# Conditioned bidirectional decay mixing with top-k routed feed-forward network

A Trainium2 kernel in Tile, and a series of changes to it. Each change is traced through the code, then its result is given.

For each batch the kernel transposes `f` on `PE`, takes exponentials on `A`, runs forward and backward decay scans on `V`, and stores the gated ratio to `yscr`. It then ranks tokens by a router score, gathers the top 512 rows, and runs a two-layer feed-forward on them with fp16 high and low halves before scattering the rows to `out`. Batch 0 goes through `first_cond` under `tc.manual_schedule()`, where each engine keeps code order and the stages of neighbouring tiles are interleaved. The mixing and ranking of batch b+1 are generator steps placed between the matmul slots of batch b. Tile pools hand out slots at first write, and generated semaphores order the reads and writes of each tile.

## The inputs

The reference program's inputs, by name, type and shape:

~~~text
x: float32 [4, 1024, 1024]
fside_BxSxS_0: float32 [4, 1024, 1024]
cond_512: float32 [4, 256]
L0_cond_w: float32 [1024]
L0_cond_u: float32 [1024]
L0_ffn_w_r: float32 [1024]
L0_ffn_b_r: float32 []
L0_ffn_w1: float32 [1024, 4096]
L0_ffn_b1: float32 [4096]
L0_ffn_w2: float32 [4096, 1024]
L0_ffn_b2: float32 [1024]
~~~

## The kernel

This version passes the check below.

~~~python
from contextlib import ExitStack
from itertools import chain
import numpy as np
import concourse.bass as bass
import concourse.tile as tile
from concourse import bass_isa, mybir
from concourse.masks import make_identity
from concourse._compat import with_exitstack
F32 = mybir.dt.float32
F16 = mybir.dt.float16
BF16 = mybir.dt.bfloat16
I32 = mybir.dt.int32
AF = mybir.ActivationFunctionType
ALU = mybir.AluOpType
AX = mybir.AxisListType
PSUM = bass.MemoryType.PSUM
DRAM = bass.MemoryType.DRAM
B, T, C, F, TD = 4, 1024, 1024, 4096, 256
K = T // 2
P = 128
NT = T // P
NC = C // P
NF = F // P
NS = K // P
G = 2
FG = NF // G
E30 = float(np.exp(np.float32(30.0)))
@with_exitstack
def adaln_ffn(ctx, tc, x, f, cond, cw, cu, w_r, b_r, w1, b1, w2, b2, out):
    nc = tc.nc
    V, A, PE, PL, SP = nc.vector, nc.scalar, nc.tensor, nc.gpsimd, nc.sync
    const = ctx.enter_context(tc.tile_pool(name="const", bufs=1))
    sm = ctx.enter_context(tc.tile_pool(name="sm", bufs=2))
    dram = ctx.enter_context(tc.tile_pool(name="dram", bufs=1, space=DRAM))
    wpool = ctx.enter_context(tc.tile_pool(name="wpool", bufs=4))
    rawp = ctx.enter_context(tc.tile_pool(name="rawp", bufs=3))
    first = ExitStack()
    pp1 = first.enter_context(tc.tile_pool(name="pp1", bufs=1))
    pp2 = first.enter_context(tc.tile_pool(name="pp2", bufs=2))
    pq = first.enter_context(tc.tile_pool(name="pq", bufs=1, space=PSUM))
    x_rows = x.rearrange("b t c -> (b t) c")
    out_rows = out.rearrange("b t c -> (b t) c")
    yscr = [dram.tile([T, C], F32, name=f"yscr{b}") for b in range(B)]
    w1s = [dram.tile([P, 4096], F16, name=f"w1s{i}") for i in range(16)]
    w2s = [dram.tile([P, 4096], F16, name=f"w2s{i}") for i in range(16)]
    ident = const.tile([P, P], F32, name="ident")
    make_identity(nc, ident)
    ones = const.tile([P, P], F32, name="ones")
    PL.memset(ones, 1.0)
    iota = const.tile([P, K], F16, name="iota")
    PL.iota(iota, pattern=[[1, K]], base=0, channel_multiplier=0, allow_small_or_imprecise_dtypes=True)
    tok = const.tile([P, NT], F16, name="tok")
    PL.iota(tok, pattern=[[P, NT]], base=0, channel_multiplier=1, allow_small_or_imprecise_dtypes=True)
    above = const.tile([P, P], F32, name="above")
    PL.affine_select(above, ones, pattern=[[1, P]], compare_op=ALU.is_gt, fill=0.0, base=0, channel_multiplier=-1)
    one = const.tile([P, 1], F16, name="one")
    PL.memset(one, 1.0)
    ngd = const.tile([P, 2], F32, name="ngd")
    PL.memset(ngd[:, 0:1], -1e-8)
    PL.memset(ngd[:, 1:2], 1e-8)
    junk_a = const.tile([P, T], BF16, name="junk_a")
    junk_v = const.tile([P, T], BF16, name="junk_v")
    cols = const.tile([P, NF + 2 * NC], F32, name="cols")
    b1c = cols[:, 0:NF]
    wc = cols[:, NF : NF + NC]
    uc = cols[:, NF + NC : NF + 2 * NC]
    small = pp1.tile([NF + 2 * NC, P], F32, name="small")
    cnd = pp1.tile([P, B, TD], F32, name="cnd")
    wr_b = const.tile([P, C], F32, name="wr_b")
    b2_b = const.tile([P, C], F32, name="b2_b")
    br_b = const.tile([P, 1], F32, name="br_b")
    def small_inputs():
        A.dma_start(out=small[0:NF, :], in_=b1.rearrange("(a p) -> a p", p=P))
        A.dma_start(out=small[NF : NF + NC, :], in_=cw.rearrange("(a p) -> a p", p=P))
        A.dma_start(out=small[NF + NC : NF + 2 * NC, :], in_=cu.rearrange("(a p) -> a p", p=P))
        A.dma_start(out=cnd, in_=cond.rearrange("(o b) t -> o b t", o=1).to_broadcast([P, B, TD]))
        A.dma_start(out=wr_b, in_=w_r.rearrange("(o c) -> o c", o=1).to_broadcast([P, C]))
        A.dma_start(out=b2_b, in_=b2.rearrange("(o c) -> o c", o=1).to_broadcast([P, C]))
        A.dma_start(out=br_b, in_=b_r.rearrange("(o c) -> o c", o=1).to_broadcast([P, 1]))
        psm = pq.tile([P, NF + 2 * NC], F32, name="psm", tag="num")
        PE.transpose(psm, small, ident[0 : NF + 2 * NC, 0 : NF + 2 * NC])
        V.tensor_copy(cols, psm)
    def step(gen):
        return next(gen, "end") if gen is not None else "end"
    def pow2_scale(dst, src, name):
        t = sm.tile([P, 1], I32, name=f"pw_t{name}", tag="pw_t")
        e = sm.tile([P, 2], I32, name=f"pw_e{name}", tag="pw_e")
        V.tensor_scalar(t, src.bitcast(I32), 23, None, ALU.logical_shift_right)
        V.tensor_scalar(t, t, 1, None, ALU.add)
        V.tensor_scalar(t, t, 1, None, ALU.logical_shift_right)
        V.tensor_scalar(e[:, 0:1], t, -1, 205, ALU.mult, ALU.add)
        V.tensor_scalar(e[:, 1:2], t, 49, None, ALU.add)
        V.tensor_scalar(dst.bitcast(I32), e, 23, None, ALU.logical_shift_left)
    def sum_all(dst, src, pool=None, tag="pm"):
        r = sm.tile([P, 1], F32, name="sa_r")
        V.tensor_reduce(r, src, AX.X, ALU.add)
        ps = (pool or pm).tile([P, 1], F32, name="sa_ps", tag=tag)
        PE.matmul(ps, ones, r, start=True, stop=True)
        V.tensor_copy(dst, ps)
    dec = const.tile([P, B, NC], F32, name="dec")
    ngc = const.tile([P, B], F32, name="ngc")
    b1n = const.tile([P, 1], F32, name="b1n")
    def decays():
        csum = const.tile([P, B], F32, name="csum")
        V.tensor_reduce(csum, cnd, AX.X, ALU.add)
        tf = const.tile([P, B], F32, name="tf")
        A.activation(tf, csum, AF.Tanh, scale=0.5)
        V.tensor_scalar(tf, tf, 0.5, 0.5, ALU.mult, ALU.add)
        dsc = const.tile([P, B], F32, name="dsc")
        V.tensor_scalar(dsc, tf, 0.5, 0.5, ALU.mult, ALU.add)
        V.tensor_scalar(ngc, tf, -0.1, -0.4, ALU.mult, ALU.add)
        dw = const.tile([P, NC], F32, name="dw")
        A.activation(dw, wc, AF.Exp)
        A.activation(dw, dw, AF.Exp, scale=-1.0)
        for b in range(B):
            V.tensor_scalar(dec[:, b, :], dw, dsc[:, b : b + 1], None, ALU.mult)
        b1s = sm.tile([P, 1], F32, name="b1s", bufs=1)
        A.activation(junk_a[:, 0:NF], b1c, AF.Square, accum_out=b1s)
        sum_all(b1n, b1s, pq, "num")
    w1r = w1.rearrange("(kc p) (i c) -> i p kc c", p=P, c=2 * P)
    w2r = w2.rearrange("(i a p) (h c) -> h i p a c", p=P, a=4, h=2)
    frob = [[const.tile([P, 1], F32, name=f"frob{k}{g}") for g in range(G)] for k in range(2)]
    wsc = [[const.tile([P, 2], F32, name=f"wsc{k}{g}") for g in range(G)] for k in range(2)]
    NCH = 16 // G
    def wload(k, i, name):
        raw = rawp.tile([P, 2048], F32, name=f"{name}{k}_{i}", tag="raw")
        if k == 0:
            SP.dma_start(out=raw.rearrange("p (a c) -> p a c", a=8), in_=w1r[i])
        else:
            SP.dma_start(out=raw.rearrange("p (a c) -> p a c", a=4), in_=w2r[i % 2, i // 2])
        return raw
    def weight_stats(k, g, pool=None, tag="pm"):
        st = const.tile([P, NCH], F32, name=f"st{k}{g}")
        raws = [wload(k, g * NCH, "raws")]
        for i in range(NCH):
            yield
            if i + 1 < NCH:
                raws.append(wload(k, g * NCH + i + 1, "raws"))
            A.activation(raws[i], raws[i], AF.Square, accum_out=st[:, i : i + 1])
        yield
        sum_all(frob[k][g], st, pool, tag)
        pow2_scale(wsc[k][g], frob[k][g], f"w{k}{g}")
    state = [dict() for _ in range(B)]
    def cond_tile(b, ct):
        st = state[b]
        if ct == 0:
            st["scp"] = sm.tile([P, NT, NC], F32, name="scp")
            st["sqp"] = sm.tile([P, NC], F32, name="sqp")
        cs = slice(ct * P, (ct + 1) * P)
        d = dec[:, b, ct : ct + 1]
        db_ = d.to_broadcast([P, T])
        v = {}
        def load():
            v["fk"] = cp2.tile([P, NT, P], F32, name="fk", tag="fk")
            SP.dma_start(out=v["fk"], in_=f[b].rearrange("(n p) c -> p n c", p=P)[:, :, cs])
            v["xs"] = cp2.tile([P, NT, P], F32, name="xs", bufs=3)
            SP.dma_start(out=v["xs"], in_=x[b].rearrange("(n p) c -> p n c", p=P)[:, :, cs])
        def s0():
            v["kps"] = kps = pc.tile([P, T], F32, name="kps", tag="pc")
            for n in range(NT):
                PE.transpose(kps[:, n * P : (n + 1) * P], v["fk"][:, n, :], ident)
            v["ek"] = cp1.tile([P, T], F32, name="ek")
            A.activation(v["ek"], kps, AF.Exp)
            v["eu"] = cp1.tile([P, T], F32, name="eu")
            A.activation(v["eu"], kps, AF.Exp, bias=uc[:, ct : ct + 1])
        def s1():
            v["ekv"] = cp1.tile([P, T], F32, name="ekv")
            V.scalar_tensor_tensor(v["ekv"], v["ek"], E30, v["kps"], ALU.min, ALU.mult)
            v["euv"] = cp1.tile([P, T], F32, name="euv")
            V.scalar_tensor_tensor(v["euv"], v["eu"], E30, v["kps"], ALU.min, ALU.mult)
            V.tensor_scalar(v["ek"], v["ek"], E30, None, ALU.min)
            SP.dma_start(out=out[b].rearrange("(n p) c -> p n c", p=P)[:, :, cs], in_=v["xs"])
        def scan2(fw, bw, src):
            v[fw] = cp1.tile([P, T], F32, name=fw)
            V.tensor_tensor_scan(v[fw], db_, v[src], 0.0, ALU.mult, ALU.add)
            v[bw] = cp1.tile([P, T + 1], F32, name=bw)
            PL.memset(v[bw][:, T : T + 1], 0.0)
            V.tensor_tensor_scan(v[bw][:, 0:T][:, ::-1], db_, v[src][:, ::-1], 0.0, ALU.mult, ALU.add)
        def s2():
            scan2("df", "bb", "ek")
        def s3():
            scan2("nf", "nb", "ekv")
        def s4():
            df = v["df"]
            V.scalar_tensor_tensor(df, v["bb"][:, 1 : T + 1], d, df, ALU.mult, ALU.add)
            V.scalar_tensor_tensor(df, v["eu"], E30, df, ALU.min, ALU.add)
            V.tensor_scalar(df, df, 1e-8, None, ALU.max)
            v["r0"] = r0 = cp1.tile([P, T], F32, name="r0")
            A.preload_act_table_set("natural_log_exp_and_others")
            A.activation(r0, df, AF.Ln)
            A.activation(r0, r0, AF.Exp, scale=-1.0)
        def s4b():
            nf = v["nf"]
            V.scalar_tensor_tensor(nf, v["nb"][:, 1 : T + 1], d, nf, ALU.mult, ALU.add)
            V.tensor_tensor(nf, nf, v["euv"], ALU.add)
        def s5():
            df, nf, r0 = v["df"], v["nf"], v["r0"]
            V.tensor_tensor(df, df, r0, ALU.mult)
            V.scalar_tensor_tensor(nf, nf, ngc[:, b : b + 1], r0, ALU.mult, ALU.mult)
            V.scalar_tensor_tensor(nf, df, 2.0, nf, ALU.subtract, ALU.mult)
        def s6():
            v["qps"] = qps = pc.tile([P, NT, P], F32, name="qps", tag="pc")
            for n in range(NT):
                PE.transpose(qps[:, n, :], v["nf"][:, n * P : (n + 1) * P], ident)
            v["y"] = cp1.tile([P, NT, P], F32, name="y")
            A.activation(v["y"], v["xs"], AF.Tanh, scale=0.5)
        def s7():
            y = v["y"]
            V.scalar_tensor_tensor(y, y, 1.0, v["qps"], ALU.add, ALU.mult)
            for n in range(NT):
                V.scalar_tensor_tensor(
                    junk_v[:, n * P : (n + 1) * P], y[:, n, :], 1.0, wr_b[:, cs], ALU.mult, ALU.mult,
                    accum_out=st["scp"][:, n, ct : ct + 1],
                )
            A.activation(junk_a[:, 0:T], y.rearrange("p n c -> p (n c)"), AF.Square, accum_out=st["sqp"][:, ct : ct + 1])
        def s8():
            SP.dma_start(out=yscr[b].rearrange("(n p) c -> p n c", p=P)[:, :, cs], in_=v["y"])
        v.update(load=load, s0=s0, s1=s1, s2=s2, s3=s3, s4=s4, s4b=s4b, s5=s5, s6=s6, s7=s7, s8=s8)
        return v
    def cond_steps(b):
        tiles = [cond_tile(b, ct) for ct in range(NC)]
        tiles[0]["load"]()
        tiles[0]["s0"]()
        for i in range(NC + 1):
            t = tiles[i] if i < NC else None
            p = tiles[i - 1] if i else None
            if t:
                if i + 1 < NC:
                    tiles[i + 1]["load"]()
                t["s1"]()
                yield
            if p:
                p["s6"]()
            if t:
                t["s2"]()
                yield
                t["s4"]()
                yield
                t["s3"]()
                yield
            if p:
                p["s7"]()
            if t:
                t["s4b"]()
            yield
            if p:
                p["s8"]()
            if t:
                if i + 1 < NC:
                    tiles[i + 1]["s0"]()
                t["s5"]()
                yield
    def first_tile(ct):
        b = 0
        st = state[0]
        cs = slice(ct * P, (ct + 1) * P)
        d = dec[:, 0, ct : ct + 1]
        db_ = d.to_broadcast([P, T])
        v = {}
        def load():
            v["fk"] = pp2.tile([P, NT, P], F32, name="fk0")
            SP.dma_start(out=v["fk"], in_=f[b].rearrange("(n p) c -> p n c", p=P)[:, :, cs])
            v["xs"] = pp2.tile([P, NT, P], F32, name="xs0", bufs=3)
            SP.dma_start(out=v["xs"], in_=x[b].rearrange("(n p) c -> p n c", p=P)[:, :, cs])
        def s0():
            v["kps"] = kps = pq.tile([P, T], F32, name="kps0")
            for n in range(NT):
                PE.transpose(kps[:, n * P : (n + 1) * P], v["fk"][:, n, :], ident)
            v["ek"] = pp2.tile([P, T], F32, name="ek0")
            A.activation(v["ek"], kps, AF.Exp)
            v["eu"] = pp2.tile([P, T], F32, name="eu0")
            A.activation(v["eu"], kps, AF.Exp, bias=uc[:, ct : ct + 1])
            PL.tensor_scalar(v["ek"], v["ek"], E30, None, ALU.min)
            PL.tensor_scalar(v["eu"], v["eu"], E30, None, ALU.min)
            v["y"] = pp2.tile([P, NT, P], F32, name="y0", bufs=4)
            A.activation(v["y"], v["xs"], AF.Tanh, scale=0.5)
        def scan2(fw, bw, src):
            v[fw] = pp2.tile([P, T], F32, name=fw + "0")
            V.tensor_tensor_scan(v[fw], db_, v[src], 0.0, ALU.mult, ALU.add)
            v[bw] = pp2.tile([P, T + 1], F32, name=bw + "0")
            V.memset(v[bw][:, T : T + 1], 0.0)
            V.tensor_tensor_scan(v[bw][:, 0:T][:, ::-1], db_, v[src][:, ::-1], 0.0, ALU.mult, ALU.add)
        def sums(name, fw, bw, last):
            v[name] = ps = pq.tile([P, NT, P], F32, name=name, bufs=2 if name == "den" else 1)
            for n in range(NT):
                sl = slice(n * P, (n + 1) * P)
                PE.matmul(ps[:, n, :], v[fw][:, sl], ident, start=True, stop=False)
                PE.matmul(ps[:, n, :], v[bw][:, n * P + 1 : (n + 1) * P + 1], v["dg"], start=False, stop=False)
                PE.matmul(ps[:, n, :], v[last][:, sl], ident, start=False, stop=True)
        def s1():
            v["ekv"] = pp1.tile([P, T], F32, name="ekv0")
            V.tensor_tensor(v["ekv"], v["ek"], v["kps"], ALU.mult)
            v["euv"] = pp2.tile([P, T], F32, name="euv0")
            V.tensor_tensor(v["euv"], v["eu"], v["kps"], ALU.mult)
            SP.dma_start(out=out[b].rearrange("(n p) c -> p n c", p=P)[:, :, cs], in_=v["xs"])
        def s2():
            v["dg"] = dg = pp2.tile([P, P], F32, name="dg0")
            V.tensor_scalar(dg, ident, d, None, ALU.mult)
            scan2("df", "bb", "ek")
            scan2("nf", "nb", "ekv")
            sums("den", "df", "bb", "eu")
        def s2b():
            sums("num", "nf", "nb", "euv")
        def s3():
            v["r0"] = r0 = pp1.tile([P, NT, P], F32, name="r00")
            A.preload_act_table_set("natural_log_exp_and_others")
            A.activation(r0, v["den"], AF.Relu, bias=ngd[:, 0:1])
            A.activation(r0, r0, AF.Ln, bias=ngd[:, 1:2])
            A.activation(r0, r0, AF.Exp, scale=-1.0)
        def s4():
            r0 = v["r0"]
            v["e"] = e = pp1.tile([P, NT, P], F32, name="e0")
            V.scalar_tensor_tensor(e, v["den"], 1e-8, r0, ALU.max, ALU.mult)
        def s4b():
            r0, y, e = v["r0"], v["y"], v["e"]
            V.scalar_tensor_tensor(r0, v["num"], ngc[:, b : b + 1], r0, ALU.mult, ALU.mult)
            V.scalar_tensor_tensor(e, e, 2.0, r0, ALU.subtract, ALU.mult)
            V.scalar_tensor_tensor(y, y, 1.0, e, ALU.add, ALU.mult)
            SP.dma_start(out=yscr[b].rearrange("(n p) c -> p n c", p=P)[:, :, cs], in_=y)
        def s5():
            y = v["y"]
            for n in range(NT):
                V.scalar_tensor_tensor(
                    junk_v[:, n * P : (n + 1) * P], y[:, n, :], 1.0, wr_b[:, cs], ALU.mult, ALU.mult,
                    accum_out=st["scp"][:, n, ct : ct + 1],
                )
            A.activation(junk_a[:, 0:T], y.rearrange("p n c -> p (n c)"), AF.Square, accum_out=st["sqp"][:, ct : ct + 1])
        v.update(load=load, s0=s0, s1=s1, s2=s2, s2b=s2b, s3=s3, s4=s4, s4b=s4b, s5=s5)
        return v
    def first_cond(extra):
        st = state[0]
        st["scp"] = sm.tile([P, NT, NC], F32, name="scp")
        st["sqp"] = sm.tile([P, NC], F32, name="sqp")
        tiles = [first_tile(ct) for ct in range(NC)]
        tiles[0]["load"]()
        small_inputs()
        tiles[1]["load"]()
        tiles[0]["s0"]()
        decays()
        step(extra)
        for i in range(NC):
            if i + 2 < NC:
                tiles[i + 2]["load"]()
            tiles[i]["s1"]()
            if i:
                tiles[i - 1]["s3"]()
            if i + 1 < NC:
                tiles[i + 1]["s0"]()
            if i:
                tiles[i - 1]["s2b"]()
            step(extra)
            tiles[i]["s2"]()
            if i:
                tiles[i - 1]["s4"]()
            if i > 1:
                tiles[i - 2]["s5"]()
            if i:
                tiles[i - 1]["s4b"]()
        step(extra)
        tiles[-1]["s3"]()
        tiles[-1]["s2b"]()
        tiles[-2]["s5"]()
        tiles[-1]["s4"]()
        tiles[-1]["s4b"]()
        tiles[-1]["s5"]()
    def topk_steps(b):
        st = state[b]
        sc = sm.tile([P, NT], F32, name="sc")
        V.tensor_reduce(sc, st["scp"], AX.X, ALU.add)
        V.tensor_scalar(sc, sc, br_b, None, ALU.add)
        m = sm.tile([P, 1], F32, name="m")
        V.tensor_reduce(m, st["sqp"], AX.X, ALU.add)
        st["ma"] = ma = sm.tile([P, 1], F32, name="ma")
        PL.partition_all_reduce(ma, m, P, bass_isa.ReduceOp.max)
        sps = pc.tile([P, T], F32, name="sps", tag="pc")
        for n in range(NT):
            PE.transpose(sps[:, n * P : (n + 1) * P], sc[:, n : n + 1].to_broadcast([P, P]), ident)
        st["ysc"] = ysc = sm.tile([P, 2], F32, name="ysc")
        pow2_scale(ysc, ma, f"y{b}")
        row = cp1.tile([P, T], F32, name="row", tag="euv")
        A.activation(row[:, 0 : T // 2], sps[:, 0 : T // 2], AF.Copy)
        V.tensor_copy(row[:, T // 2 : T], sps[:, T // 2 : T])
        yield
        rk = pm.tile([P, NT], F32, name="rk", tag="pm")
        for n in range(NT):
            s = sc[:, n : n + 1]
            lo, hi = n * P, (n + 1) * P
            bt = cp2.tile([P, T + P], F16, name="bt")
            V.tensor_scalar(bt[:, 0:hi], row[:, 0:hi], s, None, ALU.is_lt)
            if hi < T:
                V.tensor_scalar(bt[:, hi:T], row[:, hi:T], s, None, ALU.is_le)
            V.scalar_tensor_tensor(bt[:, T : T + P], row[:, lo:hi], s, above, ALU.is_equal, ALU.mult)
            for i in range(NT):
                PE.matmul(rk[:, i : i + 1], bt[:, i * P : (i + 1) * P], one, start=(n == 0 and i == 0), stop=False)
            PE.matmul(rk[:, n : n + 1], bt[:, T : T + P], one, start=False, stop=(n == NT - 1))
            if n % 4 == 3:
                yield
        rank = sm.tile([P, NT], F32, name="rank")
        V.tensor_copy(rank, rk)
        ips = pm.tile([P, NS], F32, name="ips", tag="pm")
        for n in range(NT):
            hot = cp2.tile([P, K], F16, name="hot")
            V.tensor_scalar(hot, iota, rank[:, n : n + 1], None, ALU.is_equal)
            for s in range(NS):
                PE.matmul(
                    ips[:, s : s + 1], hot[:, s * P : (s + 1) * P], tok[:, n : n + 1],
                    start=(n == 0 and s == 0), stop=(n == NT - 1 and s == NS - 1),
                )
        st["idx"] = idx = sm.tile([P, NS], I32, name="idx")
        V.tensor_copy(idx, ips)
        st["idg"] = idg = sm.tile([P, NS], I32, name="idg", bufs=3)
        V.tensor_scalar(idg, ips, float(b * T), None, ALU.add)
        ysel = [None] * NS
        def gather(s):
            if b == 0:
                ysel[s] = ffn.tile([P, C], F32, name=f"ysel{s}", tag=f"xb{s}")
            else:
                ysel[s] = cp2.tile([P, C], F32, name=f"ysel{s}", tag="fk")
            PL.indirect_dma_start(
                out=ysel[s], out_offset=None, in_=yscr[b],
                in_offset=bass.IndirectOffsetOnAxis(ap=idx[:, s : s + 1], axis=0),
                bounds_check=T - 1, oob_is_err=False,
            )
        ahead = NS if b == 0 else 2
        for s in range(ahead):
            gather(s)
        yield
        yield
        st["xT"] = xT = ffn.tile([P, NC, 2, K], F16, name="xT")
        for s in range(NS):
            for h in range(2):
                ps = pm.tile([P, 4, P], F32, name="xps", tag="pm")
                for k in range(4):
                    kc = h * 4 + k
                    PE.transpose(ps[:, k, :], ysel[s][:, kc * P : (kc + 1) * P], ident)
                hi = xT[:, h * 4 : h * 4 + 4, 0, s * P : (s + 1) * P]
                lo = xT[:, h * 4 : h * 4 + 4, 1, s * P : (s + 1) * P]
                A.activation(hi, ps, AF.Copy, scale=st["ysc"][:, 0:1])
                V.scalar_tensor_tensor(lo, ps, st["ysc"][:, 0:1], hi, ALU.mult, ALU.subtract)
            if s + ahead < NS:
                gather(s + ahead)
            yield
    def base_load(b):
        st = state[b]
        st["xb"] = []
        for s in range(NS):
            t = ffn.tile([P, C], F32, name=f"xb{s}")
            PL.indirect_dma_start(
                out=t, out_offset=None, in_=x_rows,
                in_offset=bass.IndirectOffsetOnAxis(ap=st["idg"][:, s : s + 1], axis=0),
                bounds_check=B * T - 1, oob_is_err=False,
            )
            st["xb"].append(t)
    def base_bias(b, s):
        t = state[b]["xb"][s]
        V.tensor_tensor(t, t, b2_b, ALU.add)
    def h_scale(b, g):
        st = state[b]
        hb = sm.tile([P, 1], F32, name="hb")
        V.tensor_scalar(hb, st["ma"], frob[0][g], b1n, ALU.mult, ALU.add)
        V.tensor_scalar(hb, hb, 2.0, None, ALU.mult)
        hsc = sm.tile([P, 2], F32, name="hsc", bufs=3)
        pow2_scale(hsc, hb, f"h{b}{g}")
        iv1 = sm.tile([P, 1], F32, name="iv1", bufs=3)
        V.tensor_tensor(iv1, st["ysc"][:, 1:2], wsc[0][g][:, 1:2], ALU.mult)
        st["hsc"], st["iv1"] = hsc, iv1
    order = []
    for g in range(G):
        order += [(0, g * NCH + i) for i in range(NCH)]
        order += [(1, (g * NCH // 2 + i) * 2 + h) for h in range(2) for i in range(NCH // 2)]
    NO = len(order)
    wt_of = {}
    def fetch(n):
        if n >= NO * B or n in wt_of:
            return
        b, (k, i) = n // NO, order[n % NO]
        if b == 0:
            wt_of[n] = [wload(k, i, "raw"), None]
        else:
            wt = wpool.tile([P, 2, 2048], F16, name=f"w{k}_{i}", tag="w")
            SP.dma_start(out=wt.rearrange("p a c -> p (a c)"), in_=(w1s, w2s)[k][i])
            wt_of[n] = [None, wt]
    def convert(n, part):
        if n >= NO:
            return
        k, i = order[n]
        g = i // NCH
        if part == 0:
            wt_of[n][1] = wpool.tile([P, 2, 2048], F16, name=f"w{k}_{i}", tag="w")
        raw, wt = wt_of[n]
        sl = slice(part * 1024, part * 1024 + 1024)
        s = wsc[k][g][:, 0:1]
        A.activation(wt[:, 0, sl], raw[:, sl], AF.Copy, scale=s)
        V.scalar_tensor_tensor(wt[:, 1, sl], raw[:, sl], s, wt[:, 0, sl], ALU.mult, ALU.subtract)
    def store(n):
        if 0 <= n < NO:
            k, i = order[n]
            SP.dma_start(out=(w1s, w2s)[k][i], in_=wt_of[n][1].rearrange("p a c -> p (a c)"))
    def l1_slot(b, g, n, j, fl):
        st = state[b]
        fc = g * FG + fl
        wt = wt_of[n][1].rearrange("p l (k c) -> p l k c", k=8)
        xT, hsc, iv1 = st["xT"], st["hsc"], st["iv1"]
        ps = pm.tile([P, K], F32, name="l1", tag="pm")
        js = slice(j * P, (j + 1) * P)
        for kc in range(NC):
            PE.matmul(ps, wt[:, 0, kc, js], xT[:, kc, 0, :], start=(kc == 0), stop=False)
            PE.matmul(ps, wt[:, 0, kc, js], xT[:, kc, 1, :], start=False, stop=False)
            PE.matmul(ps, wt[:, 1, kc, js], xT[:, kc, 0, :], start=False, stop=(kc == NC - 1))
        ht = ffn.tile([P, 2, K], F16, name=f"h{fl}")
        st["hs"].append(ht)
        h32 = h32p.tile([P, K], F32, name="h32")
        def act():
            A.activation(h32, ps, AF.Gelu_apprx_tanh, bias=b1c[:, fc : fc + 1], scale=iv1)
            A.activation(ht[:, 0, :], h32, AF.Copy, scale=hsc[:, 0:1])
        def dve():
            V.scalar_tensor_tensor(ht[:, 1, :], h32, hsc[:, 0:1], ht[:, 0, :], ALU.mult, ALU.subtract)
        return act, dve
    def l2_slot(b, g, n, i, half, j):
        st = state[b]
        hs = st["hs"]
        wt = wt_of[n][1].rearrange("p l (a c) -> p l a c", a=4)
        last_i = i == NCH // 2 - 1
        for s in (2 * j, 2 * j + 1):
            if i == 0:
                st["acc"][s] = pm.tile([P, 512], F32, name="acc", tag="pm")
            acc = st["acc"][s]
            ss = slice(s * P, (s + 1) * P)
            for a in range(4):
                ht = hs[4 * i + a]
                PE.matmul(acc, ht[:, 0, ss], wt[:, 0, a, :], start=(i == 0 and a == 0), stop=False)
                PE.matmul(acc, ht[:, 0, ss], wt[:, 1, a, :], start=False, stop=False)
                PE.matmul(acc, ht[:, 1, ss], wt[:, 0, a, :], start=False, stop=(last_i and a == 3))
        if not last_i:
            return None
        iv2, hsl = st["iv2"], slice(half * 512, (half + 1) * 512)
        pairs = [(st["xb"][s], st["acc"][s]) for s in (2 * j, 2 * j + 1)]
        def fin():
            for xb, acc in pairs:
                V.scalar_tensor_tensor(xb[:, hsl], acc, iv2, xb[:, hsl], ALU.mult, ALU.add)
        return fin
    def scatter(b, s):
        st = state[b]
        PL.indirect_dma_start(
            out=out_rows, out_offset=bass.IndirectOffsetOnAxis(ap=st["idg"][:, s : s + 1], axis=0),
            in_=st["xb"][s], in_offset=None, bounds_check=B * T - 1, oob_is_err=False,
        )
    stats = weight_stats(0, 0, pq, "kps0")
    with tc.manual_schedule():
        first_cond(stats)
        while step(stats) != "end":
            pass
        first.close()
        pc = ctx.enter_context(tc.tile_pool(name="pc", bufs=1, space=PSUM))
        pm = ctx.enter_context(tc.tile_pool(name="pm", bufs=6, space=PSUM))
        ffn = ctx.enter_context(tc.tile_pool(name="ffn", bufs=1))
        h32p = ctx.enter_context(tc.tile_pool(name="h32p", bufs=2))
        cp1 = ctx.enter_context(tc.tile_pool(name="cp1", bufs=1))
        cp2 = ctx.enter_context(tc.tile_pool(name="cp2", bufs=2))
        fetch(0)
        fetch(1)
        stats = weight_stats(1, 0)
        step(stats)
        for n, _ in enumerate(topk_steps(0)):
            if n == 0:
                h_scale(0, 0)
            if n == 3:
                for p in range(2):
                    convert(0, p)
    tc.no_sync_barrier()
    later = []
    for b in range(B):
        st = state[b]
        st["acc"] = [None] * NS
        base_load(b)
        nxt = chain(cond_steps(b + 1), topk_steps(b + 1)) if b + 1 < B else None
        s = 0
        for g in range(G):
            st["hs"] = []
            work = [("l1", i, j, 0) for i in range(NCH) for j in range(2)]
            work += [("l2", i, j, h) for h in range(2) for i in range(NCH // 2) for j in range(2)]
            for kind, i, j, half in work:
                n = b * NO + s // 2
                if j == 0:
                    fetch(n + 2)
                    if n + 3 >= NO:
                        fetch(n + 3)
                if kind == "l2" and i == 0 and half == 0 and j == 0:
                    st["iv2"] = sm.tile([P, 1], F32, name="iv2")
                    V.tensor_tensor(st["iv2"], st["hsc"][:, 1:2], wsc[1][g][:, 1:2], ALU.mult)
                acts, dves = [q for q in later if q[0] == "a"], [q for q in later if q[0] == "v"]
                fins = [q for q in later if q[0] == "f"]
                later = []
                for q in acts + fins:
                    q[1]()
                if kind == "l1":
                    act, dve = l1_slot(b, g, n, j, 2 * i + j)
                    later += [("a", act), ("v", dve)]
                else:
                    fin = l2_slot(b, g, n, i, half, j)
                    if fin:
                        later.append(("f", fin))
                if n + 1 < NO:
                    convert(n + 1, j)
                if b == 0:
                    if j == 1:
                        store(n)
                    if s in (15, 31):
                        stats = weight_stats(*((0, 1) if s == 15 else (1, 1)))
                        step(stats)
                    elif s % 3 != 2:
                        step(stats)
                if nxt is not None:
                    step(nxt)
                for q in dves:
                    q[1]()
                if 4 <= s < 4 + NS:
                    base_bias(b, s - 4)
                if s == 30:
                    h_scale(b, 1)
                if s == 63 and b + 1 < B:
                    while step(nxt) != "end":
                        pass
                    h_scale(b + 1, 0)
                s += 1
        for q in later:
            q[1]()
        later = []
        for q in range(NS):
            scatter(b, q)
_INS = [
    'x', 'fside_BxSxS_0', 'cond_512', 'L0_cond_w', 'L0_cond_u', 'L0_ffn_w_r', 'L0_ffn_b_r',
    'L0_ffn_w1', 'L0_ffn_b1', 'L0_ffn_w2', 'L0_ffn_b2',
]
_OUTS = [((4, 1024, 1024), 'float32')]
def kernel(**inputs):
    import numpy as _np
    import concourse.bacc as _bacc
    import concourse.tile as _tile
    from concourse import mybir as _mybir
    from concourse.bass_utils import run_bass_kernel_spmd as _run
    nc = _bacc.Bacc("TRN2", target_bir_lowering=False, num_devices=1)
    arrays, args = {}, []
    for name in _INS:
        a = _np.ascontiguousarray(inputs[name])
        if a.ndim == 0:
            a = a.reshape(1)
        arrays[f"in_{name}_dram"] = a
        args.append(nc.dram_tensor(f"in_{name}_dram", a.shape, _mybir.dt.from_np(a.dtype), kind="ExternalInput").ap())
    for i, (shape, dtype) in enumerate(_OUTS):
        dt = _mybir.dt.from_np(_np.dtype(dtype))
        args.append(nc.dram_tensor(f"out_{i}_dram", shape, dt, kind="ExternalOutput").ap())
    with _tile.TileContext(nc) as tc:
        adaln_ffn(tc, *args)
    r = _run(nc, [arrays], core_ids=[0])
    got = tuple(r.results[0][f"out_{i}_dram"] for i in range(len(_OUTS)))
    return got[0]
~~~

## The check

Each version is built for the chip and then run in the instruction-level simulator with its race detector on. The run must end, and the outputs must be finite and agree with the reference within bounds. A version can fail by a data race (a PSUM bank conflict among them), a semaphore race, a deadlock, NaN or inf, wrong values, a read of memory that it has not written, or a refusal by the build. The simulator fills memory that was never written with NaN and refuses most reads of bytes that still belong to an earlier tile. Tile gives a tile its slot at its first write; tiles of one tag take their slots in the order in which the code first writes them, while other ready work may be reordered; a deadlock over slots is found when the kernel is built.

## Change 1, to the kernel above

~~~diff
--- before.py
+++ after.py
@@ -272,13 +272,13 @@
             A.activation(v["eu"], kps, AF.Exp, bias=uc[:, ct : ct + 1])
             PL.tensor_scalar(v["ek"], v["ek"], E30, None, ALU.min)
             PL.tensor_scalar(v["eu"], v["eu"], E30, None, ALU.min)
-            v["y"] = pp2.tile([P, NT, P], F32, name="y0", bufs=4)
+            v["y"] = pp2.tile([P, NT, P], F32, name="y0", bufs=3)
             A.activation(v["y"], v["xs"], AF.Tanh, scale=0.5)
         def scan2(fw, bw, src):
             v[fw] = pp2.tile([P, T], F32, name=fw + "0")
             V.tensor_tensor_scan(v[fw], db_, v[src], 0.0, ALU.mult, ALU.add)
             v[bw] = pp2.tile([P, T + 1], F32, name=bw + "0")
-            V.memset(v[bw][:, T : T + 1], 0.0)
+            PL.memset(v[bw][:, T : T + 1], 0.0)
             V.tensor_tensor_scan(v[bw][:, 0:T][:, ::-1], db_, v[src][:, ::-1], 0.0, ALU.mult, ALU.add)
         def sums(name, fw, bw, last):
             v[name] = ps = pq.tile([P, NT, P], F32, name=name, bufs=2 if name == "den" else 1)
@@ -299,7 +299,6 @@
             scan2("df", "bb", "ek")
             scan2("nf", "nb", "ekv")
             sums("den", "df", "bb", "eu")
-        def s2b():
             sums("num", "nf", "nb", "euv")
         def s3():
             v["r0"] = r0 = pp1.tile([P, NT, P], F32, name="r00")
@@ -308,24 +307,20 @@
             A.activation(r0, r0, AF.Ln, bias=ngd[:, 1:2])
             A.activation(r0, r0, AF.Exp, scale=-1.0)
         def s4():
-            r0 = v["r0"]
+            r0, y = v["r0"], v["y"]
             v["e"] = e = pp1.tile([P, NT, P], F32, name="e0")
             V.scalar_tensor_tensor(e, v["den"], 1e-8, r0, ALU.max, ALU.mult)
-        def s4b():
-            r0, y, e = v["r0"], v["y"], v["e"]
             V.scalar_tensor_tensor(r0, v["num"], ngc[:, b : b + 1], r0, ALU.mult, ALU.mult)
             V.scalar_tensor_tensor(e, e, 2.0, r0, ALU.subtract, ALU.mult)
             V.scalar_tensor_tensor(y, y, 1.0, e, ALU.add, ALU.mult)
             SP.dma_start(out=yscr[b].rearrange("(n p) c -> p n c", p=P)[:, :, cs], in_=y)
-        def s5():
-            y = v["y"]
             for n in range(NT):
                 V.scalar_tensor_tensor(
                     junk_v[:, n * P : (n + 1) * P], y[:, n, :], 1.0, wr_b[:, cs], ALU.mult, ALU.mult,
                     accum_out=st["scp"][:, n, ct : ct + 1],
                 )
             A.activation(junk_a[:, 0:T], y.rearrange("p n c -> p (n c)"), AF.Square, accum_out=st["sqp"][:, ct : ct + 1])
-        v.update(load=load, s0=s0, s1=s1, s2=s2, s2b=s2b, s3=s3, s4=s4, s4b=s4b, s5=s5)
+        v.update(load=load, s0=s0, s1=s1, s2=s2, s3=s3, s4=s4)
         return v
     def first_cond(extra):
         st = state[0]
@@ -346,23 +341,13 @@
                 tiles[i - 1]["s3"]()
             if i + 1 < NC:
                 tiles[i + 1]["s0"]()
-            if i:
-                tiles[i - 1]["s2b"]()
             step(extra)
             tiles[i]["s2"]()
             if i:
                 tiles[i - 1]["s4"]()
-            if i > 1:
-                tiles[i - 2]["s5"]()
-            if i:
-                tiles[i - 1]["s4b"]()
         step(extra)
         tiles[-1]["s3"]()
-        tiles[-1]["s2b"]()
-        tiles[-2]["s5"]()
         tiles[-1]["s4"]()
-        tiles[-1]["s4b"]()
-        tiles[-1]["s5"]()
     def topk_steps(b):
         st = state[b]
         sc = sm.tile([P, NT], F32, name="sc")
~~~

The change gives `y0` three buffers, moves a `memset` to `PL`, and folds `s2b` into `s2`, and `s4b` and `s5` into `s4`. Two things are to be checked: whether `s4` of one tile can finish reading the single `num` slot without waiting on the next tile's `s2`, and whether the `y0` slot that `s0` takes has had all its readers issued earlier.

Iteration i issues `s2` of tile i and then `s4` of tile i-1. The matmuls of `sums("num", "nf", "nb", "euv")` hold `PE` until `V` has read tile i-1's `num` in `s4`, since `num` has one slot. Ahead of that read, `V` has from `s2` only the `dg` product and four scans over `ek` and `ekv`. None of these reads `num`, and `df0`, `bb0`, `nf0` and `nb0` have two buffers, so their slots need only the sums of tile i-2. The `PL` memsets stand behind the clamps of `s0`, whose transposes `PE` has ahead of `s2`. The inputs that `s4` takes from tile i-1 come from its own `s0`, sums and `s3`, all issued before. `V` therefore reaches the read while `PE` is held, and the slot comes free.

At iteration i the `Tanh` of `s0` takes the `y0` slot of tile i-2, because three tiles can be live. The products, the `yscr` store and the `Square` of tile i-2 all stand in its `s4`, issued in iteration i-1. Tile 3, at i = 2, follows the `s4` of tile 0, issued at i = 1. The `num` slot is released by `V`, which does not wait on the held matmuls, and the `y0` slot by work already queued ahead.

Verdict: it passes the check.

Result: the version passed the check.

## Change 2, to the kernel above

~~~diff
--- before.py
+++ after.py
@@ -381,6 +381,8 @@
         A.activation(row[:, 0 : T // 2], sps[:, 0 : T // 2], AF.Copy)
         V.tensor_copy(row[:, T // 2 : T], sps[:, T // 2 : T])
         yield
+        st["ysc"] = ysc = sm.tile([P, 2], F32, name="ysc")
+        pow2_scale(ysc, ma, f"y{b}")
         rk = pm.tile([P, NT], F32, name="rk", tag="pm")
         for n in range(NT):
             s = sc[:, n : n + 1]
@@ -545,29 +547,26 @@
             out=out_rows, out_offset=bass.IndirectOffsetOnAxis(ap=st["idg"][:, s : s + 1], axis=0),
             in_=st["xb"][s], in_offset=None, bounds_check=B * T - 1, oob_is_err=False,
         )
-    stats = weight_stats(0, 0, pq, "kps0")
-    with tc.manual_schedule():
-        first_cond(stats)
-        while step(stats) != "end":
-            pass
-        first.close()
-        pc = ctx.enter_context(tc.tile_pool(name="pc", bufs=1, space=PSUM))
-        pm = ctx.enter_context(tc.tile_pool(name="pm", bufs=6, space=PSUM))
-        ffn = ctx.enter_context(tc.tile_pool(name="ffn", bufs=1))
-        h32p = ctx.enter_context(tc.tile_pool(name="h32p", bufs=2))
-        cp1 = ctx.enter_context(tc.tile_pool(name="cp1", bufs=1))
-        cp2 = ctx.enter_context(tc.tile_pool(name="cp2", bufs=2))
-        fetch(0)
-        fetch(1)
-        stats = weight_stats(1, 0)
-        step(stats)
-        for n, _ in enumerate(topk_steps(0)):
-            if n == 0:
-                h_scale(0, 0)
-            if n == 3:
-                for p in range(2):
-                    convert(0, p)
-    tc.no_sync_barrier()
+    stats = weight_stats(0, 0, pq, "num")
+    first_cond(stats)
+    while step(stats) != "end":
+        pass
+    first.close()
+    pc = ctx.enter_context(tc.tile_pool(name="pc", bufs=1, space=PSUM))
+    pm = ctx.enter_context(tc.tile_pool(name="pm", bufs=6, space=PSUM))
+    ffn = ctx.enter_context(tc.tile_pool(name="ffn", bufs=1))
+    h32p = ctx.enter_context(tc.tile_pool(name="h32p", bufs=2))
+    cp1 = ctx.enter_context(tc.tile_pool(name="cp1", bufs=1))
+    cp2 = ctx.enter_context(tc.tile_pool(name="cp2", bufs=2))
+    fetch(0)
+    fetch(1)
+    stats = weight_stats(1, 0)
+    step(stats)
+    for n, _ in enumerate(topk_steps(0)):
+        if n == 3:
+            convert(0, 0)
+            convert(0, 1)
+    h_scale(0, 0)
     later = []
     for b in range(B):
         st = state[b]
~~~

The change drops `manual_schedule` and `no_sync_barrier`, moves the first statistics sum to tag `num`, delays `h_scale(0, 0)`, and allocates `ysc` a second time. Two things are to be checked: whether every reader of `ysc` gets a written tile still holding its slot, and whether the `sa_ps` tile can take and release the `num` slot between its neighbours under free scheduling.

Each `topk_steps` now writes two `ysc` tiles from the two slots of `sm`. No line reads the first, because `st["ysc"]` is rebound after the first `yield`, so it can be released after its own writes. The `xT` copies and both `h_scale` calls read the second, which `pow2_scale` has filled. The last of these is `h_scale(b, 1)` at `s == 30`. `cond_steps` yields 8 × 6 + 1 = 49 times, so the next batch first writes `ysc` at s = 49, behind every reader of the older tile. `h_scale(0, 0)` still precedes the first `l1_slot`.

`weight_stats` yields nine times, and the tenth `step(extra)`, after the loop, runs `sum_all`. In code order the `num` tag then holds tile 6's `num`, `sa_ps`, and tile 7's `num`. Tile 6's is read by `s4b` inside iteration 7, and that read needs nothing from the sum. `sa_ps` needs `ones` and `r`, and `V.tensor_copy(dst, ps)` releases it without touching tile 7. First writes of one tag keep code order, and none of these waits is for work later in the code, so free scheduling closes no circle.

Verdict: it passes the check.

Result: the version passed the check.

## Change 3, to the kernel above

~~~diff
--- before.py
+++ after.py
@@ -272,7 +272,7 @@
             A.activation(v["eu"], kps, AF.Exp, bias=uc[:, ct : ct + 1])
             PL.tensor_scalar(v["ek"], v["ek"], E30, None, ALU.min)
             PL.tensor_scalar(v["eu"], v["eu"], E30, None, ALU.min)
-            v["y"] = pp2.tile([P, NT, P], F32, name="y0", bufs=4)
+            v["y"] = pp2.tile([P, NT, P], F32, name="y0", bufs=3)
             A.activation(v["y"], v["xs"], AF.Tanh, scale=0.5)
         def scan2(fw, bw, src):
             v[fw] = pp2.tile([P, T], F32, name=fw + "0")
~~~

The change lowers the buffers of `y0` in `first_tile` from four to three. Two things are to be checked: whether the `Square` in `s5` that last reads a `y0` tile is ahead, on `A`, of the `Tanh` in `s0` that takes its slot, and whether the `yscr` store issued in `s4b` has read its `y0` tile before that slot is rewritten.

Iteration i calls `s0` of tile i+1 before `s2` of tile i, and `s5` of tile i-2 only after it. Before iteration 2, the `s0` calls of tiles 0, 1 and 2 have put their `Tanh` outputs in the three `y0` slots. At i = 2, `s0` of tile 3 needs a slot. Tile 0 is released only after its `Square` in `s5`, and `if i > 1:` first lets that call run at i = 2, later in the same iteration. Tiles 1 and 2 reach `s5` later still.

Under `tc.manual_schedule()` queue `A` keeps code order. Tile 3's `Tanh` waits for tile 0's slot, that slot waits for tile 0's `Square`, and the `Square` stands behind the `Tanh` on `A`. The circle is closed. `PE` still runs tile 4's transposes, but their `Exp` readers are stuck on `A`, so tile 5's transposes cannot get the one `kps0` slot either.

The `yscr` store of tile 0 is issued in `s4b` at i = 1, ahead of tile 3's `Tanh`, and the slot is not released before the store has read it. That place holds; the build stops on `y0`.

Verdict: it deadlocks.

Result: the version deadlocked.

~~~text
DeadlockException: Deadlock detected!
Tile y0_412 (needed by I-413, InstActivation from kernel.py::276) is waiting for a slot of tag 'y0' (without tag= or offset=, a tile's tag is its name) of pool 'pp2' (bufs=3); all of that tag's slots are held by y0_188, y0_239, y0_310.
Tile kps0_619 (needed by I-620, InstMatmult from kernel.py::268) is waiting for a slot of tag 'kps0' (without tag= or offset=, a tile's tag is its name) of pool 'pq' (bufs=1); all of that tag's slots are held by kps0_508.
If the tiles on a line above must be live at the same time, raise bufs= for their tag or give some of them another tag.
  line 653, in kernel: with _tile.TileContext(nc) as tc:
~~~

## Change 4, on top of change 1

~~~diff
--- before.py
+++ after.py
@@ -295,7 +295,7 @@
             SP.dma_start(out=out[b].rearrange("(n p) c -> p n c", p=P)[:, :, cs], in_=v["xs"])
         def s2():
             v["dg"] = dg = pp2.tile([P, P], F32, name="dg0")
-            V.tensor_scalar(dg, ident, d, None, ALU.mult)
+            PL.tensor_scalar(dg, ident, d, None, ALU.mult)
             scan2("df", "bb", "ek")
             scan2("nf", "nb", "ekv")
             sums("den", "df", "bb", "eu")
@@ -530,7 +530,7 @@
             out=out_rows, out_offset=bass.IndirectOffsetOnAxis(ap=st["idg"][:, s : s + 1], axis=0),
             in_=st["xb"][s], in_offset=None, bounds_check=B * T - 1, oob_is_err=False,
         )
-    stats = weight_stats(0, 0, pq, "kps0")
+    stats = weight_stats(0, 0, pq, "num")
     with tc.manual_schedule():
         first_cond(stats)
         while step(stats) != "end":
~~~

The change computes `dg0` on `PL` and gives the PSUM tile of the first `weight_stats` the tag `num` in place of `kps0`. Two things are to be checked: whether the `num` slot can be released to `sa_ps` without needing work queued behind the sum on `V`, and whether `dg0` is complete before the `PE` matmuls in `sums` read it.

`weight_stats` yields nine times, and `first_cond` calls `step(extra)` once before the loop, eight times in it and once after. The tenth call therefore runs `sum_all`, ahead of `tiles[-1]["s3"]()` and `tiles[-1]["s4"]()`. By then `s2` of tile 7 has filled the only `num` slot, and the one reader of that tile is `V.scalar_tensor_tensor(r0, v["num"], ...)` in its `s4`.

On `V` the code order is `V.tensor_reduce(r, src, AX.X, ALU.add)`, `V.tensor_copy(dst, ps)`, the scale arithmetic, then `s4` of tile 7. The matmul into `sa_ps` waits for the `num` slot. The copy waits for that matmul. The read of tile 7's `num` stands behind the copy, and `tc.manual_schedule()` keeps it there. The slot is freed only by that read, so with one slot and one holder the circle closes at `sa_ps`.

`dg0` is written by `PL` from `ident` and `d`, both in SBUF. The `bw` matmuls of `sums` read it as a tracked tile, so `PE` waits for the completion of the `PL` write. That place holds, and the build ends in a deadlock over `num`.

Verdict: it deadlocks.

Result: the version deadlocked.

~~~text
DeadlockException: Deadlock detected!
Tile sa_ps_1058 (needed by I-1059, InstMatmult from kernel.py::98) is waiting for a slot of tag 'num' of pool 'pq' (bufs=1); all of that tag's slots are held by num_1016.
If the tiles on a line above must be live at the same time, raise bufs= for their tag or give some of them another tag.
  line 638, in kernel: with _tile.TileContext(nc) as tc:
~~~

## Change 5, on top of change 1

~~~diff
--- before.py
+++ after.py
@@ -272,7 +272,7 @@
             A.activation(v["eu"], kps, AF.Exp, bias=uc[:, ct : ct + 1])
             PL.tensor_scalar(v["ek"], v["ek"], E30, None, ALU.min)
             PL.tensor_scalar(v["eu"], v["eu"], E30, None, ALU.min)
-            v["y"] = pp2.tile([P, NT, P], F32, name="y0", bufs=3)
+            v["y"] = pp2.tile([P, NT, P], F32, name="y0")
             A.activation(v["y"], v["xs"], AF.Tanh, scale=0.5)
         def scan2(fw, bw, src):
             v[fw] = pp2.tile([P, T], F32, name=fw + "0")
@@ -295,7 +295,7 @@
             SP.dma_start(out=out[b].rearrange("(n p) c -> p n c", p=P)[:, :, cs], in_=v["xs"])
         def s2():
             v["dg"] = dg = pp2.tile([P, P], F32, name="dg0")
-            V.tensor_scalar(dg, ident, d, None, ALU.mult)
+            PL.tensor_scalar(dg, ident, d, None, ALU.mult)
             scan2("df", "bb", "ek")
             scan2("nf", "nb", "ekv")
             sums("den", "df", "bb", "eu")
~~~

The change gives `y0` the two buffers of its pool `pp2` and computes `dg0` on `PL`. Two things are to be checked: whether the `Tanh` in `s0` can get a `y0` slot without waiting on a `Square` in `s4` queued after it on `A`, and whether `dg0` is complete before the `PE` matmuls in `sums` read it.

`s0` of tile 0 runs before the loop and `s0` of tile 1 at i = 0, so their two `Tanh` outputs hold both `y0` slots. At i = 1 the code calls `s3` of tile 0, `s0` of tile 2, `s2` of tile 1, and then `s4` of tile 0. The last line of that `s4` is the `Square` on `A` that reads tile 0's `y`.

Inside `tc.manual_schedule()` queue `A` keeps this order, and the Trainium skill's page "PSUM — Partial Sum Buffer" describes the ScalarE queue as strict FIFO. Tile 2's `Tanh` needs tile 0's slot, which is released only when every reader is done. `V` and `SP` can finish their reads of tile 0, because `s3` of tile 0 is ahead on `A`. The `Square` cannot start, since it stands behind the waiting `Tanh`. Tile 1 is released later still, by its `s4` at i = 2. Two slots, two holders and one queue close the circle.

`dg0` is a tile written by `PL` and read by the `bw` matmuls of `sums`. That tracked dependency makes `PE` wait for the write to complete, so this place holds. The deadlock is over `y0`.

Verdict: it deadlocks.

Result: the version deadlocked.

~~~text
DeadlockException: Deadlock detected!
Tile y0_335 (needed by I-336, InstActivation from kernel.py::276) is waiting for a slot of tag 'y0' (without tag= or offset=, a tile's tag is its name) of pool 'pp2' (bufs=2); all of that tag's slots are held by y0_188, y0_239.
If the tiles on a line above must be live at the same time, raise bufs= for their tag or give some of them another tag.
  line 638, in kernel: with _tile.TileContext(nc) as tc:
~~~
